# A change to a kernel

A Trainium2 kernel in raw Bass. Each change is traced through the code before it is run; then its result is given, and at the end why.

## The inputs

From the reference program:

~~~python
kernel_name = 'mk_adaln_ffn_d1_seqx_r8_3888e0'
~~~

The reference program's inputs, by name, type and shape:

~~~text
x: float32 [8, 128, 256]
cond_2048: float32 [8, 256]
L0_cond_Wq: float32 [128, 128]
L0_cond_Wk: float32 [128, 128]
L0_cond_Wv: float32 [128, 128]
L0_cond_b: float32 [1]
L0_ffn_w_gate: float32 [1024, 256]
L0_ffn_w_up: float32 [1024, 256]
L0_ffn_w_down: float32 [256, 1024]
L0_ffn_ln_weight: float32 [1024]
~~~

## The kernel

This version passes the check below. Parts that the changes do not touch are left out, as marked.

~~~python
import concourse.bass as bass
from concourse import mybir
from contextlib import ExitStack
B, C, T = 8, 128, 256
NH, DH = 16, 8
I = 1024
P = 128
NHP = NH // 2
QT = T // P
SPLITS = ((0, 0), (0, 1), (0, 2), (1, 0), (1, 1), (2, 0))
SLOTS = 8
MAX_ROWS = slice(5 * SLOTS + 6, 11 * SLOTS, SLOTS)
BIAS_ROWS = slice(5 * SLOTS + 7, 11 * SLOTS, SLOTS)
LOADS = 2 * len(SPLITS) + 2
SCALE = 1.0 / DH ** 0.5
NEG = 1.0e30
EPS = 1e-5
RMS_EPS = 1e-6
QMAX = 127.0
MAGIC = 12582912.0
GROUPS = (0, 1, 3, B)
HEAD_COLS = 2 * (DH + 1)
PAIR_COLS = 2 * HEAD_COLS
BF16_ONES = 1.0019378662109375
LAG = 1
FIRST, LAST = -1, B
QK_SLOTS = {(-1, 0): 3, (-1, 2): 4, (-1, 4): 5, (-1, 7): 6, (0, 7): 7}
V_SLOTS = {(-1, 1): 1, (-1, 3): 2, (-1, 5): 3, (0, 1): 4, (0, 3): 5, (0, 5): 6, (1, 0): 7}
WEIGHT_SUM_SLOTS = {(-1, 4): 0, (-1, 5): 1, (-1, 6): 2, (-1, 7): 3, (1, 3): 4, (1, 7): 5}
WEIGHT_TOTAL_SLOT = (2, 0)
EARLY = (("qk", 1), ("v", 0), ("qk", 2))
ROUNDED_ON_ACT = range(B - 2)
NP_RING = 6
RING = 4
def has(b):
    return 0 <= b < B
def steps(n):
    return range(8 if n < B else 4)
def extra_unit(n, k):
    if (n, k) in QK_SLOTS:
        return "qk", QK_SLOTS[n, k]
    if (n, k) in V_SLOTS:
        return "v", V_SLOTS[n, k]
    if k == 2 and has(n):
        return "rows", 2 * n + 1
    if k == 3 and has(n - 2):
        return "ints", n - 2
    if k == 6 and has(n + 1):
        return "rows", 2 * n + 2
    if (n, k) == WEIGHT_TOTAL_SLOT:
        return "total", 0
    return None
def unit_numbers():
    order = list(EARLY)
    for n in range(FIRST, LAST + 1):
        for k in steps(n):
            pair = 8 * n + k - LAG
            ongoing = 0 <= pair < 8 * B
            names = (("t", 2 * pair) if ongoing else None, extra_unit(n, k), ("t", 2 * pair + 1) if ongoing else None)
            order += [name for name in names if name]
    order.append(("ints", B - 1))
    return {name: u for u, name in enumerate(order)}
def adaln_ffn_kernel(nc, x, cond, wqkT, wvT, att_b, wgT, wuT, wdT, ln_w, out):
    f32 = mybir.dt.float32
    bf16 = mybir.dt.bfloat16
    ALU = mybir.AluOpType
    ACT = mybir.ActivationFunctionType
    AX = mybir.AxisListType
    bias_scr = nc.dram_tensor("bias_scr", (B, 2, 3, T), bf16).ap()
    ctx = ExitStack()
    with ctx:
        def sb(name, shape, dt):
            return ctx.enter_context(nc.sbuf_tensor(name, shape, dt))
        def pb(name, shape, dt):
            return ctx.enter_context(nc.psum_tensor(name, shape, dt))
        def sem(name):
            return ctx.enter_context(nc.semaphore(name))
# ... lines 78 to 87 left out
        idle_rows = sb("idle_rows", [P, 2 * T], bf16)
        ident_f = sb("ident_f", [P, P], f32)
        ident_b = sb("ident_b", [P, P], bf16)
        ones_f = sb("ones_f", [P, P], f32)
        qk_f = sb("qk_f", [P, 4, 2, T], f32)
        qk_r = sb("qk_r", [P, 2, T], f32)
        parts = sb("parts", [P, 2, 2, 3, T], bf16)
        k_st = [sb(f"k_st{r}", [P, NHP, T], bf16) for r in range(RING)]
# ... lines 96 to 100 left out
        nm_rows = sb("nm_rows", [24, 2, QT * P], bf16)
        probs = sb("probs", [P, NP_RING, 2, T], f32)
        y_raw = sb("y_raw", [P, 2, T], f32)
        y_rec = sb("y_rec", [P, 16, 2], f32)
        y_n = sb("y_n", [P, QT, C], f32)
        y_amax = sb("y_amax", [P, B], f32)
        y_step = sb("y_step", [P, B], f32)
        y_qs = sb("y_qs", [P, B], f32)
        y_m = sb("y_m", [P, T], f32)
        ffn_x = sb("ffn_x", [P, QT, B, C], bf16)
        w_f = sb("w_f", [P, 3, 2048], f32)
        w_q = sb("w_q", [P, 3, 2048], bf16)
        w_abs = sb("w_abs", [P, 6], f32)
        w_tot = sb("w_tot", [P, 6], f32)
# ... lines 115 to 137 left out
        h_os = sb("h_os", [P, B], f32)
        h_m = sb("h_m", [P, 2, I], f32)
        h_q = sb("h_q", [P, 2, I], bf16)
        h_T = sb("h_T", [P, 2, 8, P], bf16)
        o_sb = sb("o_sb", [P, 2, T], f32)
        s_ps = pb("s_ps", [P, 2, 2, 2, T], f32)
        t_ps = pb("t_ps", [P, 2, 2, T], f32)
        y_ps = [pb(f"y_ps{r}", [P, 512], f32) for r in range(2)]
        wqk_in = sem("wqk_in")
        wv_in = sem("wv_in")
        x_in = [sem(f"x_in{r}") for r in range(3)]
# ... lines 149 to 170 left out
        parts_step = sem("parts_step")
        s_ready = sem("s_ready")
        unit_ready = sem("unit_ready")
        unit_free = sem("unit_free")
        y_cleared = sem("y_cleared")
        qk0_ready = sem("qk0_ready")
        q0_copied = sem("q0_copied")
        idle_rows_ready = sem("idle_rows_ready")
        s_maxed = sem("s_maxed")
        nm_step = sem("nm_step")
        pv_done = sem("pv_done")
        y_raw_ready = sem("y_raw_ready")
        yT_ready = sem("yT_ready")
        yn_step = sem("yn_step")
        ync_ready = sem("ync_ready")
        yq_scale = sem("yq_scale")
        ym_ready = sem("ym_ready")
        scales_ready = sem("scales_ready")
        gu_ready = sem("gu_ready")
        silu_done = sem("silu_done")
# ... lines 191 to 203 left out
        o_ready = sem("o_ready")
        unit = unit_numbers()
        def t_bank(u):
            return t_ps[:, u % 2].rearrange("p e t -> p (e t)")
        def load_part(queue, b, side, part):
            stack = (q_st, k_st)[side][b % RING]
            for slot in range(len(SPLITS)):
                if SPLITS[slot][side] == part:
                    queue.dma_start(stack[slot::SLOTS], parts[:, b % 2, side, part, :]).then_inc(stack_in[b % RING], 16)
        block = ctx.enter_context(nc.Block())
        @block.sync
        def _(sp):
            def load_x(r):
                b0, b1 = GROUPS[r], GROUPS[r + 1]
                sp.dma_start(x_sb[:, b0:b1, :], x[b0:b1].rearrange("b c t -> c b t")).then_inc(x_in[r], 16)
            def load_mask(r):
                b0, b1 = GROUPS[r], GROUPS[r + 1]
                sp.dma_start(mask_bc[:, b0:b1, :].rearrange("p b t -> p (b t)"),
                             cond[b0:b1].rearrange("b t -> (b t)").partition_broadcast(P)).then_inc(mask_bc_in[r], 16)
            def load_rows(b):
                if b < RING:
                    sp.wait_ge(q_zeroed, b + 1)
                    sp.wait_ge(k_zeroed, b + 1)
                    sp.wait_ge(small_const, 2)
                    sp.dma_start(q_st[b % RING][BIAS_ROWS], ones6[:, :, :].to_broadcast([6, NHP, T]))\
                      .then_inc(stack_in[b % RING], 16)
                else:
                    sp.wait_ge(unit_ready, unit["t", 16 * (b - RING + 1) - 1] + 1)
                    sp.dma_start(q_st[b % RING][MAX_ROWS], zeros6[:, :, :].to_broadcast([6, NHP, T]))\
                      .then_inc(stack_in[b % RING], 16)
            def load_bias(b):
                if b == 0:
                    sp.wait_ge(bias_stored, 16)
                sp.dma_start(k_st[b % RING][BIAS_ROWS],
                             bias_scr[b].rearrange("i k t -> (i k) t").unsqueeze(1).to_broadcast([6, NHP, T]))\
                  .then_inc(stack_in[b % RING], 16)
            def load_high(b, side):
                sp.wait_ge(hi_ready, b + 1)
                load_part(sp, b, side, 0)
            def load_low(b, sides):
                for part in (1, 2):
                    sp.wait_ge(parts_step, 3 * b + 1 + part)
                    for side in sides:
                        load_part(sp, b, side, part)
            def load_max_rows(b, tau):
                g = 2 * b + tau
                sp.wait_ge(unit_free, unit["rows", g] + 1)
                sp.dma_start(q_st[b % RING][MAX_ROWS, 4 * tau:4 * tau + 4, :], nm_rows[:, g % 2, :])\
                  .then_inc(nm_in[g % 2], 16)
            def load_weights(m):
                sp.dma_start(w_f[:, m, :].rearrange("p (a n) -> p a n", a=(2, 2, 8)[m]),
                             (wgT, wuT, wdT)[m].rearrange("(a p) n -> p a n", p=P)).then_inc(w_in[m], 16)
# ... lines 256 to 260 left out
            load_x(1)
            sp.dma_start(wv_sb[:, :], wvT).then_inc(wv_in, 16)
            load_mask(1)
            load_x(2)
            load_rows(0)
            load_high(0, 0)
            sp.wait_ge(bias_step, 7)
            sp.dma_start(bias_scr, bias_parts[:, :, :, :].to_broadcast([B, 2, 3, T])).then_inc(bias_stored, 16)
            load_low(0, (0,))
            load_bias(0)
            load_mask(2)
            load_weights(0)
            for n in range(FIRST, LAST + 1):
                if has(n + 2):
# ... lines 275 to 294 left out
        def _(pool):
# ... lines 296 to 337 left out
                pool.tensor_scalar(part[2], r[1], -1.0, 1.0, ALU.mult, ALU.mult).then_inc(nm_step, 1)
            def split_parts(b):
                lot, qk = parts[:, b % 2], qk_f[:, b % 4]
                pool.wait_ge(unit_free, unit["qk", b] + 1)
                if b in GROUPS:
                    pool.wait_ge(mask_bc_in[GROUPS.index(b)], 16)
                pool.tensor_tensor(qk[:, 1, :], qk[:, 1, :], mask_bc[:, b, :], ALU.mult).then_inc(k_masked, 1)
                pool.wait_ge(k_masked, b + 1)
                if b >= 2:
                    pool.wait_ge(stack_in[(b - 2) % RING], 16 * LOADS * ((b - 2) // RING + 1))
                pool.tensor_scalar(lot[:, :, 0, :], qk, 1.0, 1.0, ALU.mult, ALU.mult).then_inc(hi_ready, 1)
                pool.wait_ge(hi_ready, b + 1)
                pool.wait_ge(parts_step, 3 * b)
                pool.tensor_tensor(qk_r[:, :, :], qk, lot[:, :, 0, :], ALU.subtract).then_inc(parts_step, 1)
                pool.wait_ge(parts_step, 3 * b + 1)
                pool.tensor_scalar(lot[:, :, 1, :], qk_r[:, :, :], 1.0, 1.0, ALU.mult, ALU.mult).then_inc(parts_step, 1)
                pool.wait_ge(parts_step, 3 * b + 2)
                pool.tensor_tensor(lot[:, :, 2, :], qk_r[:, :, :], lot[:, :, 1, :], ALU.subtract)\
                    .then_inc(parts_step, 1)
            def quantize_weights(step):
                m, k = divmod(step, 2)
                if k == 0:
                    pool.wait_ge(wscale_step, 3)
                    pool.wait_ge(abs_done, 6)
                    pool.tensor_scalar(w_f[:, m, :], w_f[:, m, :], w_inv[:, m:m + 1], MAGIC, ALU.mult, ALU.add)\
                        .then_inc(w_rounded, 1)
                else:
                    pool.wait_ge(w_clipped, 2 * m + 2)
                    pool.tensor_scalar(w_q[:, m, :], w_f[:, m, :], 1.0, -MAGIC, ALU.mult, ALU.add)\
                        .then_inc(w_ready, 1)
# ... lines 368 to 379 left out
            def weight_hidden(u):
                b, f = divmod(u, 2)
                pool.wait_ge(hid_done, u + 1)
                if b >= 3:
                    pool.wait_ge(hm_done, b - 2)
                pool.tensor_tensor(hw[:, b % 3, 512 * f:512 * f + 512], hid[:, b % 2, f, :],
                                   ln_bc[:, 512 * f:512 * f + 512], ALU.mult).then_inc(hw_done, 1)
            def hidden_rms(b):
                c = slice(b, b + 1)
                pool.wait_ge(scales_ready, 10 if b == B - 1 else 5)
                pool.wait_ge(sq_done, b + 1)
                pool.tensor_scalar(h_ms[:, c], h_ssq[:, c], u_sq[:, c], RMS_EPS, ALU.mult, ALU.add).then_inc(hs_pool, 1)
                pool.wait_ge(hs_pool, 4 * b + 1)
                pool.tensor_tensor(h_rs[:, c], h_ms[:, c], half_neg[:, :], ALU.pow).then_inc(hs_pool, 1)
                pool.wait_ge(hs_pool, 4 * b + 2)
                pool.tensor_scalar(h_lim[:, c], h_ms[:, c], h_rs[:, c], u_eps[:, c], ALU.mult, ALU.mult)\
                    .then_inc(hs_pool, 1)
                pool.tensor_tensor(h_kr[:, c], h_rs[:, c], u_down[:, c], ALU.mult).then_inc(hs_pool, 1)
# ... lines 398 to 411 left out
        def _(act):
            def take(name):
                act.wait_ge(unit_ready, unit[name] + 1)
                return t_bank(unit[name])
            def exponentials(t):
                src = take(("t", t))
                if t >= NP_RING:
                    act.wait_ge(pv_done, (t - NP_RING) // 2 + 1)
                act.activation(probs[:, t % NP_RING].rearrange("p e t -> p (e t)"), src, ACT.Exp, scale=SCALE)\
                   .then_inc(unit_free, 1)
            def copy_qk(b):
                src = take(("qk", b))
                if b >= 4:
                    act.wait_ge(parts_step, 3 * (b - 4) + 1)
                act.activation(qk_f[:, b % 4].rearrange("p a t -> p (a t)"), src, ACT.Copy).then_inc(unit_free, 1)
            def place_values(b):
                src = take(("v", b))
                vv = src[:, 0:QT * C].rearrange("p (a s d) -> p a s d", s=2, d=DH)
                dst = v_pad[:, b].rearrange("p k a (s n) -> p (k a) s n", s=2)
                act.activation(dst[:, :, :, 0:DH], vv, ACT.Copy).then_inc(unit_free, 1)
            def copy_max_rows(g):
                src = take(("rows", g))
                if g >= 2:
                    act.wait_ge(nm_in[g % 2], 16 * (g // 2))
                act.activation(nm_rows[:, g % 2, :], src.bitcast(bf16)[0:24, 0:QT * P], ACT.Copy).then_inc(unit_free, 1)
            def quantize_y(b):
                act.wait_ge(yq_scale, 3 * b + 3)
                if b:
                    act.wait_ge(unit_ready, unit["ints", b - 1] + 1)
                act.activation(y_m[:, :], y_ps[b % 2][:, 0:T], ACT.Copy, bias=MAGIC, scale=y_qs[:, b:b + 1])\
                    .then_inc(ym_ready, 1)
            def copy_y_ints(b):
                src = take(("ints", b))
                act.activation(ffn_x[:, :, b, :], src[:, 0:T].rearrange("p (a c) -> p a c", a=QT), ACT.Copy, bias=-MAGIC)\
                    .then_inc(unit_free, 1)
            def copy_y(b):
                act.wait_ge(pv_done, 8 * (b + 1))
                if b:
                    act.wait_ge(yT_ready, b)
                act.activation(y_raw[:, :, :].rearrange("p a t -> p (a t)"), y_ps[b % 2][:, :], ACT.Copy)\
                    .then_inc(y_raw_ready, 1)
            def sum_weights(q):
                m, part = divmod(q, 2)
                if part == 0:
                    act.wait_ge(w_in[m], 16)
                if q:
                    act.wait_ge(abs_done, q)
                act.activation(hid_sq[:, :], w_f[:, m, 1024 * part:1024 * part + 1024], ACT.Abs,
                               accum_out=w_abs[:, q:q + 1]).then_inc(abs_done, 1)
# ... lines 461 to 472 left out
            for n in range(FIRST, LAST + 1):
                for k in steps(n):
# ... lines 475 to 477 left out
                        copy_y(n - 1)
                    if ongoing:
                        exponentials(2 * pair)
                    if k == 0 and has(n - 2):
                        quantize_y(n - 2)
                    if (n, k) in QK_SLOTS:
                        copy_qk(QK_SLOTS[n, k])
                    if (n, k) in V_SLOTS:
# ... lines 486 to 491 left out
                        copy_max_rows(2 * n + 2)
                    if (n, k) == WEIGHT_TOTAL_SLOT:
                        src = take(("total", 0))
                        act.activation(w_tot[:, :], src[:, 0:6], ACT.Copy).then_inc(unit_free, 1)
                    if ongoing:
                        exponentials(2 * pair + 1)
                    if (n, k) in WEIGHT_SUM_SLOTS:
                        sum_weights(WEIGHT_SUM_SLOTS[n, k])
            def silu_unit(u):
                b, f = divmod(u, 2)
                if u == 0:
                    act.wait_ge(scales_ready, 5)
                if b == B - 1:
                    act.wait_ge(scales_ready, 10)
                act.wait_ge(gu_ready, u + 1)
                if u >= 2:
                    act.wait_ge(hid_done, u - 1)
                act.activation(silu_g[:, f, :], s_ps[:, f, 0].rearrange("p a t -> p (a t)"), ACT.Silu,
                               scale=g_scale[:, b:b + 1]).then_inc(silu_done, 1)
            def square_hidden(b):
                act.wait_ge(hid_done, 2 * b + 2)
                if b:
                    act.wait_ge(sq_done, b)
                act.activation(hid_sq[:, :], hid[:, b % 2].rearrange("p f n -> p (f n)"), ACT.Square,
                               accum_out=h_ssq[:, b:b + 1]).then_inc(sq_done, 1)
            def round_hidden(b):
                act.wait_ge(hm_done, b + 1)
                if b >= 2:
                    act.wait_ge(hT_ready, b - 1)
                act.activation(h_q[:, b % 2, :], h_m[:, b % 2, :], ACT.Copy, bias=-MAGIC).then_inc(hq_done, 1)
            def copy_hidden_t(b):
                act.wait_ge(hT_ready, b + 1)
                if b >= 2:
                    act.wait_ge(down_ready, b - 1)
                act.activation(h_T[:, b % 2].rearrange("p a t -> p (a t)"),
                               t_ps[:, b % 2].rearrange("p e t -> p (e t)").bitcast(bf16), ACT.Copy)\
                    .then_inc(hT_copied, 1)
# ... lines 529 to 546 left out
        def _(dve):
            def clear_stacks(r):
                dve.memset(q_st[r][:, :, :].rearrange("p h t -> p (h t)").bitcast(f32), 0.0).then_inc(q_zeroed, 1)
                dve.memset(k_st[r][:, :, :].rearrange("p h t -> p (h t)").bitcast(f32), BF16_ONES).then_inc(k_zeroed, 1)
            clear_stacks(0)
            for r in range(2):
                dve.memset(y_ps[r][:, :], 0.0).then_inc(y_cleared, 1)
            blocks = v_pad[:, :, :, :, :].rearrange("p b k a n -> p (b k a) n")
            dve.memset(blocks[:, :, DH + 1:HEAD_COLS], 0.0).then_inc(v_zeroed, 1)
            heads = v_pad[:, :, :, :, :].rearrange("p b k a (s n) -> p (b k a s) n", s=2)
            dve.memset(heads[:, :, DH:DH + 1], 1.0).then_inc(v_zeroed, 1)
            lot, qk = parts[:, 0], qk_f[:, 0]
            dve.wait_ge(qk0_ready, 2)
# ... lines 560 to 570 left out
            for r in range(1, RING):
                clear_stacks(r)
            def mean_weights():
                dve.wait_ge(unit_free, unit["total", 0] + 1)
                dve.tensor_reduce(w_sums[:, :], w_tot[:, :].rearrange("p (m q) -> p m q", q=2), AX.X, ALU.add)\
                   .then_inc(wscale_step, 1)
                dve.wait_ge(wscale_step, 1)
                dve.tensor_scalar(w_mean[:, :], w_sums[:, :], 1.0 / (I * T), EPS, ALU.mult, ALU.max)\
                   .then_inc(wscale_step, 1)
                dve.wait_ge(wscale_step, 2)
                dve.reciprocal(w_inv[:, :], w_mean[:, :]).then_inc(wscale_step, 1)
            def normalize_y(b):
                y = y_ps[b % 2][:, :].rearrange("p (a n) -> p a n", n=32)[:, :, 0:2 * (DH + 1)]
                y = y.rearrange("p a (s n) -> p a s n", s=2)
                dve.wait_ge(yT_ready, b + 1)
                dve.reciprocal(y_rec[:, :, :].unsqueeze(3), y[:, :, :, DH:DH + 1]).then_inc(yn_step, 1)
                dve.wait_ge(yn_step, 2 * b + 1)
                if b:
                    dve.wait_ge(ync_ready, b)
                dve.tensor_tensor(y_n[:, :, :].rearrange("p q (a s d) -> p (q a) s d", s=2, d=DH), y[:, :, :, 0:DH],
                                  y_rec[:, :, :].unsqueeze(3).to_broadcast([P, 16, 2, DH]), ALU.mult).then_inc(yn_step, 1)
            def scale_y(b):
                dve.wait_ge(ync_ready, b + 1)
                dve.tensor_reduce(y_amax[:, b:b + 1], y_ps[b % 2][:, 0:T], AX.X, ALU.max,
                                  apply_absolute_value=True).then_inc(yq_scale, 1)
                dve.wait_ge(yq_scale, 3 * b + 1)
                dve.tensor_scalar(y_step[:, b:b + 1], y_amax[:, b:b + 1], EPS, 1.0 / QMAX, ALU.max, ALU.mult)\
                   .then_inc(yq_scale, 1)
                dve.wait_ge(yq_scale, 3 * b + 2)
                dve.reciprocal(y_qs[:, b:b + 1], y_step[:, b:b + 1]).then_inc(yq_scale, 1)
            def clip_weights(m, half):
                if half == 0:
                    dve.wait_ge(w_rounded, m + 1)
                w = w_f[:, m, 1024 * half:1024 * half + 1024]
                dve.tensor_scalar(w, w, MAGIC + 1.0, MAGIC - 1.0, ALU.min, ALU.max).then_inc(w_clipped, 1)
            for n in range(FIRST, LAST + 1):
                for k in steps(n):
                    if 4 <= n < 7 and k in (1, 4):
                        clip_weights(n - 4, k // 4)
                    if (n, k) == (2, 1):
                        mean_weights()
                    if k == 5 and has(n - 1):
                        normalize_y(n - 1)
                    if k == 7 and has(n - 1):
                        scale_y(n - 1)
                    if has(n + 1):
                        b = n + 1
# ... lines 618 to 625 left out
            def scale_tokens(g):
                c = slice(0, B - 1) if g == 0 else slice(B - 1, B)
                dve.tensor_scalar(g_scale[:, c], y_step[:, c], w_mean[:, 0:1], None, ALU.mult).then_inc(scales_ready, 1)
                dve.tensor_scalar(u_scale[:, c], y_step[:, c], w_mean[:, 1:2], None, ALU.mult).then_inc(scales_ready, 1)
                dve.wait_ge(scales_ready, 5 * g + 2)
                dve.scalar_tensor_tensor(out=u_sq[:, c], in0=u_scale[:, c], scalar=1.0 / I, in1=u_scale[:, c],
                                         op0=ALU.mult, op1=ALU.mult).then_inc(scales_ready, 1)
                dve.tensor_scalar(u_down[:, c], u_scale[:, c], w_mean[:, 2:3], None, ALU.mult).then_inc(scales_ready, 1)
                dve.tensor_scalar(u_tmp[:, c], u_scale[:, c], 1.0 / EPS, None, ALU.mult).then_inc(u_tmp_done, 1)
                dve.wait_ge(u_tmp_done, g + 1)
                dve.reciprocal(u_eps[:, c], u_tmp[:, c]).then_inc(scales_ready, 1)
            def gate_times_up(u):
                b, f = divmod(u, 2)
                dve.wait_ge(silu_done, u + 1)
                if b >= 2:
                    dve.wait_ge(hw_done, u - 3)
                    dve.wait_ge(sq_done, b - 1)
                dve.tensor_tensor(hid[:, b % 2, f, :], silu_g[:, f, :], s_ps[:, f, 1].rearrange("p a t -> p (a t)"),
                                  ALU.mult).then_inc(hid_done, 1)
            def hidden_maximum(b):
                dve.wait_ge(hw_done, 2 * b + 2)
                dve.tensor_reduce(h_amax[:, b:b + 1], hw[:, b % 3, :], AX.X, ALU.max, apply_absolute_value=True)\
                   .then_inc(amax_done, 1)
# ... lines 649 to 667 left out
            def add_residual(b):
                dve.wait_ge(down_ready, b + 1)
                dve.wait_ge(os_done, b + 1)
                if b >= 2:
                    dve.wait_ge(out_done[b % 2], 16 * (b // 2))
                dve.scalar_tensor_tensor(out=o_sb[:, b % 2, :], in0=y_ps[b % 2][:, 0:T], scalar=h_os[:, b:b + 1],
                                         in1=x_sb[:, b, :], op0=ALU.mult, op1=ALU.add).then_inc(o_ready, 1)
            scale_tokens(0)
            normalize_y(B - 1)
# ... lines 677 to 702 left out
        def _(pe):
            def give(name):
                u = unit[name]
                if u >= 2:
                    pe.wait_ge(unit_free, u - 1)
                return t_bank(u)
            def add_weight_sums():
                dst = give(("total", 0))
                pe.wait_ge(small_const, 4)
                pe.wait_ge(abs_done, 6)
                pe.matmul(dst[:, 0:6], ones_f[:, :], w_abs[:, :], start=True, stop=True).then_inc(unit_ready, 1)
            def project_qk(b):
                dst = give(("qk", b))
                if b in GROUPS:
                    pe.wait_ge(x_in[GROUPS.index(b)], 16)
                for side in range(2):
                    last = pe.matmul(dst[:, side * T:side * T + T], wqk_sb[:, side, :], x_sb[:, b, :],
                                     start=True, stop=True)
                last.then_inc(unit_ready, 1)
            def project_v(b):
                dst = give(("v", b))
                if b == 0:
                    pe.wait_ge(wv_in, 16)
                for kt in range(QT):
                    last = pe.matmul(dst[:, kt * C:kt * C + C], x_sb[:, b, kt * P:kt * P + P], wv_sb[:, :],
                                     start=True, stop=True)
                last.then_inc(unit_ready, 1)
            def scores(b, k, i, e):
                v, qt = divmod(k, 2)
                c = 8 * b + k
                if i == 0 and e == 0:
                    if k == 0:
                        pe.wait_ge(stack_in[b % RING], 16 * LOADS * (b // RING + 1))
                    if c >= 2:
                        pe.wait_ge(s_maxed, c - 1)
                hp = 2 * v + e
                rows = slice(64 * i, 64 * i + 64)
                mm = pe.matmul(s_ps[:, c % 2, i, e, :], q_st[b % RING][rows, hp, qt * P:qt * P + P],
                               k_st[b % RING][rows, hp, :], start=True, stop=True)
                if i == 1 and e == 1:
                    mm.then_inc(s_ready, 1)
            def scores_t(pair, i, e):
# ... lines 745 to 750 left out
                    pe.wait_ge(nm_in[g % 2], 16 * (g // 2 + 1))
                u = unit["t", t]
                if e == 0:
                    pe.wait_ge(unit_free, u - 1)
                rows = slice(64 * i, 64 * i + 64)
                mm = pe.matmul(t_ps[:, u % 2, e, :], k_st[b % RING][rows, hp, kt * P:kt * P + P],
                               q_st[b % RING][rows, hp, :], start=True, stop=True)
                if e == 1:
                    mm.then_inc(unit_ready, 1)
            def values(pair):
                b, w = divmod(pair, 8)
                v, kt = divmod(w, 2)
                tau, s = divmod(v, 2)
                pe.wait_ge(unit_free, unit["t", 2 * pair + 1] + 1)
                if pair == 0:
                    pe.wait_ge(y_cleared, 2)
                    pe.wait_ge(v_zeroed, 2)
                if w == 0 and b >= 2:
                    pe.wait_ge(ym_ready, b - 1)
                for e in range(2):
                    for i in range(2):
                        j = 2 * i + e
                        a = 4 * tau + 2 * i + e
                        last = pe.matmul(y_ps[b % 2][32 * j:32 * j + HEAD_COLS, tau * T:tau * T + T],
                                         v_pad[:, b, kt, a, (DH + 1) * s:(DH + 1) * s + HEAD_COLS],
                                         probs[:, (2 * pair + 1 - i) % NP_RING, e, :],
                                         start=(s == 0 and kt == 0), stop=(s == 1 and kt == 1))
                last.then_inc(pv_done, 1)
            def transpose_maxes(g):
                dst = give(("rows", g)).bitcast(bf16)
                pe.wait_ge(ident_ready, 4)
                pe.wait_ge(nm_step, 5 * g + 5)
                for qt in range(QT):
                    last = pe.transpose(dst[0:24, qt * P:qt * P + P],
                                        nm_parts[:, qt].rearrange("p i k h -> p (i k h)"), ident_b[:, :])
                last.then_inc(unit_ready, 1)
            def y_to_positions(b):
                pe.wait_ge(y_raw_ready, b + 1)
                for qt in range(QT):
                    for tau in range(2):
                        a = 2 * qt + tau
                        last = pe.transpose(y_ps[b % 2][:, a * P:a * P + P], y_raw[:, tau, qt * P:qt * P + P],
                                            ident_f[:, :])
                last.then_inc(yT_ready, 1)
            def y_to_channels(b):
                pe.wait_ge(yn_step, 2 * b + 2)
                for qt in range(QT):
                    last = pe.transpose(y_ps[b % 2][:, qt * P:qt * P + P], y_n[:, qt, :], ident_f[:, :])
                last.then_inc(ync_ready, 1)
            def y_ints_to_positions(b):
                dst = give(("ints", b))
                pe.wait_ge(ym_ready, b + 1)
                for tt in range(QT):
                    last = pe.transpose(dst[:, tt * P:tt * P + P], y_m[:, tt * P:tt * P + P], ident_f[:, :])
                last.then_inc(unit_ready, 1)
            def keep_array_busy(times):
                for _ in range(times):
                    pe.matmul(s_ps[:, 1, 0].rearrange("p e t -> p (e t)"), idle_rows[:, 0:P], idle_rows[:, :],
                              start=True, stop=True)
            pe.wait_ge(idle_rows_ready, 1)
            keep_array_busy(5)
# ... lines 812 to 822 left out
            for n in range(FIRST, LAST + 1):
                for k in steps(n):
# ... lines 825 to 844 left out
                        y_to_channels(n - 1)
                    if (n, k) == WEIGHT_TOTAL_SLOT:
                        add_weight_sums()
                    if 0 <= pair - 2 < 8 * B:
                        values(pair - 2)
                    for e in range(2):
                        if has(n + 1):
                            scores(n + 1, k, 1, e)
                        if ongoing:
                            scores_t(pair, 0, e)
            def gate_and_up(u):
                b, f = divmod(u, 2)
                if u == 0:
                    pe.wait_ge(w_ready, 2)
                    pe.wait_ge(s_maxed, 8 * B)
                pe.wait_ge(unit_free, unit["ints", b] + 1)
                if u >= 2:
                    pe.wait_ge(hid_done, u - 1)
                for m in range(2):
                    for a in range(QT):
                        last = pe.matmul(s_ps[:, f, m].rearrange("p a t -> p (a t)"), ffn_x[:, a, b, :],
                                         w_q[:, m, a * I + 512 * f:a * I + 512 * f + 512],
                                         start=(a == 0), stop=(a == QT - 1))
                last.then_inc(gu_ready, 1)
            def transpose_hidden(b):
                pe.wait_ge(hq_done, b + 1)
                if b == 0:
                    pe.wait_ge(unit_free, len(unit))
                if b >= 2:
                    pe.wait_ge(hT_copied, b - 1)
                dst = t_ps[:, b % 2].rearrange("p e t -> p (e t)").bitcast(bf16)
                for c in range(8):
                    last = pe.transpose(dst[:, c * P:c * P + P], h_q[:, b % 2, c * P:c * P + P], ident_b[:, :])
                last.then_inc(hT_ready, 1)
            def down(b):
                pe.wait_ge(hT_copied, b + 1)
                if b == 0:
                    pe.wait_ge(w_ready, 3)
                if b < 2:
                    pe.wait_ge(ym_ready, B - 1 + b)
                if b >= 2:
                    pe.wait_ge(o_ready, b - 1)
                for c in range(8):
                    last = pe.matmul(y_ps[b % 2][:, 0:T], h_T[:, b % 2, c, :], w_q[:, 2, c * T:c * T + T],
                                     start=(c == 0), stop=(c == 7))
                last.then_inc(down_ready, 1)
            gate_and_up(0)
            y_to_positions(B - 1)
# ... lines 893 to 907 left out
_INS = ["x", "cond", "wqkT", "wvT", "att_b", "wgT", "wuT", "wdT", "ln_w"]
def kernel(x, cond_2048, L0_cond_Wq, L0_cond_Wk, L0_cond_Wv, L0_cond_b, L0_ffn_w_gate, L0_ffn_w_up,
# ... lines 910 to 913 left out
    def by_row_order(w):
        w = np.asarray(w).reshape(2, 2, 2, 2, DH, C)
        return np.ascontiguousarray(w.transpose(5, 1, 4, 0, 3, 2).reshape(C, C))
    def t(w):
        return np.ascontiguousarray(np.asarray(w).T)
# ... lines 919 to 923 left out
    for name, a in zip(_INS, given):
        arrays["in_" + name] = a
        args.append(nc.dram_tensor("in_" + name, a.shape, mybir.dt.from_np(a.dtype), kind="ExternalInput").ap())
    out = nc.dram_tensor("out_0", (B, C, T), mybir.dt.float32, kind="ExternalOutput").ap()
# ... lines 928 to 930 left out
~~~

## The check

Each version is built for the chip and then run in the instruction-level simulator with its race detector on. The run must end, and the outputs must be finite and agree with the reference within bounds. A version can fail by a data race, a semaphore race, a deadlock, NaN or inf, wrong values, a read of memory that it has not written, or a refusal by the build. The simulator fills memory that was never written with NaN and refuses most reads of bytes that still belong to an earlier tile. The race detector takes semaphore waits and drains, with what follows from them, as order. Queue order serves between TensorE's matmuls and transposes, except in the row-tile case below; on another engine it does not order a compute instruction's write after an earlier compute instruction's read, whatever the distance. It also counts as data races, when nothing orders them, two engines on one PSUM bank and 32-partition quadrant, reads included; two matmuls from different row tiles of one tiling mode into one bank and quadrant; and two Pool instructions in which different Q7 cores both read or both write the same 16 partitions, the cores being counted from each operand's start partition. A wait on an engine's compute instruction covers its earlier compute instructions. Most reads of SBUF or PSUM bytes last written under another tensor's name are refused, padding included.

## Change 1, to the kernel above

~~~diff
--- before.py
+++ after.py
@@ -24,41 +24,47 @@
 BF16_ONES = 1.0019378662109375
 LAG = 1
 FIRST, LAST = -1, B
-QK_SLOTS = {(-1, 0): 3, (-1, 2): 4, (-1, 4): 5, (-1, 7): 6, (0, 7): 7}
-V_SLOTS = {(-1, 1): 1, (-1, 3): 2, (-1, 5): 3, (0, 1): 4, (0, 3): 5, (0, 5): 6, (1, 0): 7}
+QK_SLOTS = {(-1, 3): 3, (-1, 5): 4, (-1, 7): 5, (0, 4): 6, (0, 7): 7}
+V_SLOTS = {(-1, 1): 1, (-1, 2): 2, (-1, 4): 3, (0, 1): 4, (0, 3): 5, (0, 5): 6, (1, 0): 7}
+VALUES_AT = ((4,), (5, 6), (7,), (), (0,), (1,), (2,), (3,))
+T_BANKS = 3
 WEIGHT_SUM_SLOTS = {(-1, 4): 0, (-1, 5): 1, (-1, 6): 2, (-1, 7): 3, (1, 3): 4, (1, 7): 5}
 WEIGHT_TOTAL_SLOT = (2, 0)
 EARLY = (("qk", 1), ("v", 0), ("qk", 2))
 ROUNDED_ON_ACT = range(B - 2)
-NP_RING = 6
+NP_RING = 8
 RING = 4
 def has(b):
     return 0 <= b < B
 def steps(n):
     return range(8 if n < B else 4)
-def extra_unit(n, k):
+def extra_units(n, k):
+    names = []
     if (n, k) in QK_SLOTS:
-        return "qk", QK_SLOTS[n, k]
+        names.append(("qk", QK_SLOTS[n, k]))
     if (n, k) in V_SLOTS:
-        return "v", V_SLOTS[n, k]
+        names.append(("v", V_SLOTS[n, k]))
     if k == 2 and has(n):
-        return "rows", 2 * n + 1
+        names.append(("rows", 2 * n + 1))
     if k == 3 and has(n - 2):
-        return "ints", n - 2
+        names.append(("ints", n - 2))
+    if k == 4 and has(n - 1):
+        names.append(("ypos", n - 1))
     if k == 6 and has(n + 1):
-        return "rows", 2 * n + 2
+        names.append(("rows", 2 * n + 2))
+    if k == 6 and has(n - 1):
+        names.append(("ych", n - 1))
     if (n, k) == WEIGHT_TOTAL_SLOT:
-        return "total", 0
-    return None
+        names.append(("total", 0))
+    return names
 def unit_numbers():
     order = list(EARLY)
     for n in range(FIRST, LAST + 1):
         for k in steps(n):
             pair = 8 * n + k - LAG
             ongoing = 0 <= pair < 8 * B
-            names = (("t", 2 * pair) if ongoing else None, extra_unit(n, k), ("t", 2 * pair + 1) if ongoing else None)
-            order += [name for name in names if name]
-    order.append(("ints", B - 1))
+            order += [("t", 2 * pair)] * ongoing + extra_units(n, k) + [("t", 2 * pair + 1)] * ongoing
+    order += [("ypos", B - 1), ("ych", B - 1), ("ints", B - 1)]
     return {name: u for u, name in enumerate(order)}
 def adaln_ffn_kernel(nc, x, cond, wqkT, wvT, att_b, wgT, wuT, wdT, ln_w, out):
     f32 = mybir.dt.float32
@@ -141,8 +147,8 @@
         h_T = sb("h_T", [P, 2, 8, P], bf16)
         o_sb = sb("o_sb", [P, 2, T], f32)
         s_ps = pb("s_ps", [P, 2, 2, 2, T], f32)
-        t_ps = pb("t_ps", [P, 2, 2, T], f32)
-        y_ps = [pb(f"y_ps{r}", [P, 512], f32) for r in range(2)]
+        t_ps = pb("t_ps", [P, T_BANKS, 2, T], f32)
+        y_ps = pb("y_ps", [P, 512], f32)
         wqk_in = sem("wqk_in")
         wv_in = sem("wv_in")
         x_in = [sem(f"x_in{r}") for r in range(3)]
@@ -171,8 +177,7 @@
         parts_step = sem("parts_step")
         s_ready = sem("s_ready")
         unit_ready = sem("unit_ready")
-        unit_free = sem("unit_free")
-        y_cleared = sem("y_cleared")
+        unit_free = [sem(f"unit_free{r}") for r in range(T_BANKS)]
         qk0_ready = sem("qk0_ready")
         q0_copied = sem("q0_copied")
         idle_rows_ready = sem("idle_rows_ready")
@@ -180,11 +185,8 @@
         nm_step = sem("nm_step")
         pv_done = sem("pv_done")
         y_raw_ready = sem("y_raw_ready")
-        yT_ready = sem("yT_ready")
         yn_step = sem("yn_step")
-        ync_ready = sem("ync_ready")
         yq_scale = sem("yq_scale")
-        ym_ready = sem("ym_ready")
         scales_ready = sem("scales_ready")
         gu_ready = sem("gu_ready")
         silu_done = sem("silu_done")
@@ -204,7 +206,12 @@
         o_ready = sem("o_ready")
         unit = unit_numbers()
         def t_bank(u):
-            return t_ps[:, u % 2].rearrange("p e t -> p (e t)")
+            return t_ps[:, u % T_BANKS].rearrange("p e t -> p (e t)")
+        down_ps = [y_ps, t_bank(2)]
+        def freed(name):
+            return unit_free[unit[name] % T_BANKS]
+        def wait_taken(engine, name):
+            engine.wait_ge(freed(name), unit[name] // T_BANKS + 1)
         def load_part(queue, b, side, part):
             stack = (q_st, k_st)[side][b % RING]
             for slot in range(len(SPLITS)):
@@ -247,7 +254,7 @@
                         load_part(sp, b, side, part)
             def load_max_rows(b, tau):
                 g = 2 * b + tau
-                sp.wait_ge(unit_free, unit["rows", g] + 1)
+                wait_taken(sp, ("rows", g))
                 sp.dma_start(q_st[b % RING][MAX_ROWS, 4 * tau:4 * tau + 4, :], nm_rows[:, g % 2, :])\
                   .then_inc(nm_in[g % 2], 16)
             def load_weights(m):
@@ -261,13 +268,13 @@
             load_x(1)
             sp.dma_start(wv_sb[:, :], wvT).then_inc(wv_in, 16)
             load_mask(1)
-            load_x(2)
             load_rows(0)
             load_high(0, 0)
             sp.wait_ge(bias_step, 7)
             sp.dma_start(bias_scr, bias_parts[:, :, :, :].to_broadcast([B, 2, 3, T])).then_inc(bias_stored, 16)
             load_low(0, (0,))
             load_bias(0)
+            load_x(2)
             load_mask(2)
             load_weights(0)
             for n in range(FIRST, LAST + 1):
@@ -338,7 +345,7 @@
                 pool.tensor_scalar(part[2], r[1], -1.0, 1.0, ALU.mult, ALU.mult).then_inc(nm_step, 1)
             def split_parts(b):
                 lot, qk = parts[:, b % 2], qk_f[:, b % 4]
-                pool.wait_ge(unit_free, unit["qk", b] + 1)
+                wait_taken(pool, ("qk", b))
                 if b in GROUPS:
                     pool.wait_ge(mask_bc_in[GROUPS.index(b)], 16)
                 pool.tensor_tensor(qk[:, 1, :], qk[:, 1, :], mask_bc[:, b, :], ALU.mult).then_inc(k_masked, 1)
@@ -418,37 +425,40 @@
                 if t >= NP_RING:
                     act.wait_ge(pv_done, (t - NP_RING) // 2 + 1)
                 act.activation(probs[:, t % NP_RING].rearrange("p e t -> p (e t)"), src, ACT.Exp, scale=SCALE)\
-                   .then_inc(unit_free, 1)
+                   .then_inc(freed(("t", t)), 1)
             def copy_qk(b):
                 src = take(("qk", b))
                 if b >= 4:
                     act.wait_ge(parts_step, 3 * (b - 4) + 1)
-                act.activation(qk_f[:, b % 4].rearrange("p a t -> p (a t)"), src, ACT.Copy).then_inc(unit_free, 1)
+                act.activation(qk_f[:, b % 4].rearrange("p a t -> p (a t)"), src, ACT.Copy)\
+                   .then_inc(freed(("qk", b)), 1)
             def place_values(b):
                 src = take(("v", b))
                 vv = src[:, 0:QT * C].rearrange("p (a s d) -> p a s d", s=2, d=DH)
                 dst = v_pad[:, b].rearrange("p k a (s n) -> p (k a) s n", s=2)
-                act.activation(dst[:, :, :, 0:DH], vv, ACT.Copy).then_inc(unit_free, 1)
+                act.activation(dst[:, :, :, 0:DH], vv, ACT.Copy).then_inc(freed(("v", b)), 1)
             def copy_max_rows(g):
                 src = take(("rows", g))
                 if g >= 2:
                     act.wait_ge(nm_in[g % 2], 16 * (g // 2))
-                act.activation(nm_rows[:, g % 2, :], src.bitcast(bf16)[0:24, 0:QT * P], ACT.Copy).then_inc(unit_free, 1)
+                act.activation(nm_rows[:, g % 2, :], src.bitcast(bf16)[0:24, 0:QT * P], ACT.Copy)\
+                   .then_inc(freed(("rows", g)), 1)
             def quantize_y(b):
                 act.wait_ge(yq_scale, 3 * b + 3)
                 if b:
                     act.wait_ge(unit_ready, unit["ints", b - 1] + 1)
-                act.activation(y_m[:, :], y_ps[b % 2][:, 0:T], ACT.Copy, bias=MAGIC, scale=y_qs[:, b:b + 1])\
-                    .then_inc(ym_ready, 1)
+                src = take(("ych", b))
+                act.activation(y_m[:, :], src[:, 0:T], ACT.Copy, bias=MAGIC, scale=y_qs[:, b:b + 1])\
+                    .then_inc(freed(("ych", b)), 1)
             def copy_y_ints(b):
                 src = take(("ints", b))
                 act.activation(ffn_x[:, :, b, :], src[:, 0:T].rearrange("p (a c) -> p a c", a=QT), ACT.Copy, bias=-MAGIC)\
-                    .then_inc(unit_free, 1)
+                    .then_inc(freed(("ints", b)), 1)
             def copy_y(b):
                 act.wait_ge(pv_done, 8 * (b + 1))
                 if b:
-                    act.wait_ge(yT_ready, b)
-                act.activation(y_raw[:, :, :].rearrange("p a t -> p (a t)"), y_ps[b % 2][:, :], ACT.Copy)\
+                    act.wait_ge(unit_ready, unit["ypos", b - 1] + 1)
+                act.activation(y_raw[:, :, :].rearrange("p a t -> p (a t)"), y_ps[:, :], ACT.Copy)\
                     .then_inc(y_raw_ready, 1)
             def sum_weights(q):
                 m, part = divmod(q, 2)
@@ -492,7 +502,7 @@
                         copy_max_rows(2 * n + 2)
                     if (n, k) == WEIGHT_TOTAL_SLOT:
                         src = take(("total", 0))
-                        act.activation(w_tot[:, :], src[:, 0:6], ACT.Copy).then_inc(unit_free, 1)
+                        act.activation(w_tot[:, :], src[:, 0:6], ACT.Copy).then_inc(freed(("total", 0)), 1)
                     if ongoing:
                         exponentials(2 * pair + 1)
                     if (n, k) in WEIGHT_SUM_SLOTS:
@@ -549,8 +559,6 @@
                 dve.memset(q_st[r][:, :, :].rearrange("p h t -> p (h t)").bitcast(f32), 0.0).then_inc(q_zeroed, 1)
                 dve.memset(k_st[r][:, :, :].rearrange("p h t -> p (h t)").bitcast(f32), BF16_ONES).then_inc(k_zeroed, 1)
             clear_stacks(0)
-            for r in range(2):
-                dve.memset(y_ps[r][:, :], 0.0).then_inc(y_cleared, 1)
             blocks = v_pad[:, :, :, :, :].rearrange("p b k a n -> p (b k a) n")
             dve.memset(blocks[:, :, DH + 1:HEAD_COLS], 0.0).then_inc(v_zeroed, 1)
             heads = v_pad[:, :, :, :, :].rearrange("p b k a (s n) -> p (b k a s) n", s=2)
@@ -571,7 +579,7 @@
             for r in range(1, RING):
                 clear_stacks(r)
             def mean_weights():
-                dve.wait_ge(unit_free, unit["total", 0] + 1)
+                wait_taken(dve, ("total", 0))
                 dve.tensor_reduce(w_sums[:, :], w_tot[:, :].rearrange("p (m q) -> p m q", q=2), AX.X, ALU.add)\
                    .then_inc(wscale_step, 1)
                 dve.wait_ge(wscale_step, 1)
@@ -580,18 +588,21 @@
                 dve.wait_ge(wscale_step, 2)
                 dve.reciprocal(w_inv[:, :], w_mean[:, :]).then_inc(wscale_step, 1)
             def normalize_y(b):
-                y = y_ps[b % 2][:, :].rearrange("p (a n) -> p a n", n=32)[:, :, 0:2 * (DH + 1)]
+                u = unit["ypos", b]
+                y = t_bank(u).rearrange("p (a n) -> p a n", n=32)[:, :, 0:2 * (DH + 1)]
                 y = y.rearrange("p a (s n) -> p a s n", s=2)
-                dve.wait_ge(yT_ready, b + 1)
+                dve.wait_ge(unit_ready, u + 1)
                 dve.reciprocal(y_rec[:, :, :].unsqueeze(3), y[:, :, :, DH:DH + 1]).then_inc(yn_step, 1)
-                dve.wait_ge(yn_step, 2 * b + 1)
+                dve.wait_ge(yn_step, b + 1)
                 if b:
-                    dve.wait_ge(ync_ready, b)
+                    dve.wait_ge(unit_ready, unit["ych", b - 1] + 1)
                 dve.tensor_tensor(y_n[:, :, :].rearrange("p q (a s d) -> p (q a) s d", s=2, d=DH), y[:, :, :, 0:DH],
-                                  y_rec[:, :, :].unsqueeze(3).to_broadcast([P, 16, 2, DH]), ALU.mult).then_inc(yn_step, 1)
+                                  y_rec[:, :, :].unsqueeze(3).to_broadcast([P, 16, 2, DH]), ALU.mult)\
+                   .then_inc(freed(("ypos", b)), 1)
             def scale_y(b):
-                dve.wait_ge(ync_ready, b + 1)
-                dve.tensor_reduce(y_amax[:, b:b + 1], y_ps[b % 2][:, 0:T], AX.X, ALU.max,
+                u = unit["ych", b]
+                dve.wait_ge(unit_ready, u + 1)
+                dve.tensor_reduce(y_amax[:, b:b + 1], t_bank(u)[:, 0:T], AX.X, ALU.max,
                                   apply_absolute_value=True).then_inc(yq_scale, 1)
                 dve.wait_ge(yq_scale, 3 * b + 1)
                 dve.tensor_scalar(y_step[:, b:b + 1], y_amax[:, b:b + 1], EPS, 1.0 / QMAX, ALU.max, ALU.mult)\
@@ -670,7 +681,7 @@
                 dve.wait_ge(os_done, b + 1)
                 if b >= 2:
                     dve.wait_ge(out_done[b % 2], 16 * (b // 2))
-                dve.scalar_tensor_tensor(out=o_sb[:, b % 2, :], in0=y_ps[b % 2][:, 0:T], scalar=h_os[:, b:b + 1],
+                dve.scalar_tensor_tensor(out=o_sb[:, b % 2, :], in0=down_ps[b % 2][:, 0:T], scalar=h_os[:, b:b + 1],
                                          in1=x_sb[:, b, :], op0=ALU.mult, op1=ALU.add).then_inc(o_ready, 1)
             scale_tokens(0)
             normalize_y(B - 1)
@@ -703,8 +714,8 @@
         def _(pe):
             def give(name):
                 u = unit[name]
-                if u >= 2:
-                    pe.wait_ge(unit_free, u - 1)
+                if u >= T_BANKS:
+                    pe.wait_ge(unit_free[u % T_BANKS], u // T_BANKS)
                 return t_bank(u)
             def add_weight_sums():
                 dst = give(("total", 0))
@@ -751,9 +762,9 @@
                     pe.wait_ge(nm_in[g % 2], 16 * (g // 2 + 1))
                 u = unit["t", t]
                 if e == 0:
-                    pe.wait_ge(unit_free, u - 1)
+                    pe.wait_ge(unit_free[u % T_BANKS], u // T_BANKS)
                 rows = slice(64 * i, 64 * i + 64)
-                mm = pe.matmul(t_ps[:, u % 2, e, :], k_st[b % RING][rows, hp, kt * P:kt * P + P],
+                mm = pe.matmul(t_ps[:, u % T_BANKS, e, :], k_st[b % RING][rows, hp, kt * P:kt * P + P],
                                q_st[b % RING][rows, hp, :], start=True, stop=True)
                 if e == 1:
                     mm.then_inc(unit_ready, 1)
@@ -761,17 +772,17 @@
                 b, w = divmod(pair, 8)
                 v, kt = divmod(w, 2)
                 tau, s = divmod(v, 2)
-                pe.wait_ge(unit_free, unit["t", 2 * pair + 1] + 1)
+                for i in range(2):
+                    wait_taken(pe, ("t", 2 * pair + i))
                 if pair == 0:
-                    pe.wait_ge(y_cleared, 2)
                     pe.wait_ge(v_zeroed, 2)
-                if w == 0 and b >= 2:
-                    pe.wait_ge(ym_ready, b - 1)
+                if w == 0 and b:
+                    pe.wait_ge(y_raw_ready, b)
                 for e in range(2):
                     for i in range(2):
                         j = 2 * i + e
                         a = 4 * tau + 2 * i + e
-                        last = pe.matmul(y_ps[b % 2][32 * j:32 * j + HEAD_COLS, tau * T:tau * T + T],
+                        last = pe.matmul(y_ps[32 * j:32 * j + HEAD_COLS, tau * T:tau * T + T],
                                          v_pad[:, b, kt, a, (DH + 1) * s:(DH + 1) * s + HEAD_COLS],
                                          probs[:, (2 * pair + 1 - i) % NP_RING, e, :],
                                          start=(s == 0 and kt == 0), stop=(s == 1 and kt == 1))
@@ -785,27 +796,28 @@
                                         nm_parts[:, qt].rearrange("p i k h -> p (i k h)"), ident_b[:, :])
                 last.then_inc(unit_ready, 1)
             def y_to_positions(b):
+                dst = give(("ypos", b))
                 pe.wait_ge(y_raw_ready, b + 1)
                 for qt in range(QT):
                     for tau in range(2):
                         a = 2 * qt + tau
-                        last = pe.transpose(y_ps[b % 2][:, a * P:a * P + P], y_raw[:, tau, qt * P:qt * P + P],
-                                            ident_f[:, :])
-                last.then_inc(yT_ready, 1)
+                        last = pe.transpose(dst[:, a * P:a * P + P], y_raw[:, tau, qt * P:qt * P + P], ident_f[:, :])
+                last.then_inc(unit_ready, 1)
             def y_to_channels(b):
-                pe.wait_ge(yn_step, 2 * b + 2)
+                dst = give(("ych", b))
+                wait_taken(pe, ("ypos", b))
                 for qt in range(QT):
-                    last = pe.transpose(y_ps[b % 2][:, qt * P:qt * P + P], y_n[:, qt, :], ident_f[:, :])
-                last.then_inc(ync_ready, 1)
+                    last = pe.transpose(dst[:, qt * P:qt * P + P], y_n[:, qt, :], ident_f[:, :])
+                last.then_inc(unit_ready, 1)
             def y_ints_to_positions(b):
                 dst = give(("ints", b))
-                pe.wait_ge(ym_ready, b + 1)
+                wait_taken(pe, ("ych", b))
                 for tt in range(QT):
                     last = pe.transpose(dst[:, tt * P:tt * P + P], y_m[:, tt * P:tt * P + P], ident_f[:, :])
                 last.then_inc(unit_ready, 1)
             def keep_array_busy(times):
                 for _ in range(times):
-                    pe.matmul(s_ps[:, 1, 0].rearrange("p e t -> p (e t)"), idle_rows[:, 0:P], idle_rows[:, :],
+                    pe.matmul(y_ps[:, :], idle_rows[:, 0:P], idle_rows[:, :],
                               start=True, stop=True)
             pe.wait_ge(idle_rows_ready, 1)
             keep_array_busy(5)
@@ -845,8 +857,11 @@
                         y_to_channels(n - 1)
                     if (n, k) == WEIGHT_TOTAL_SLOT:
                         add_weight_sums()
-                    if 0 <= pair - 2 < 8 * B:
-                        values(pair - 2)
+                    for w in VALUES_AT[k]:
+                        if has(n - (k < 3)):
+                            values(8 * (n - (k < 3)) + w)
+                    if n < 0:
+                        keep_array_busy(2)
                     for e in range(2):
                         if has(n + 1):
                             scores(n + 1, k, 1, e)
@@ -857,7 +872,7 @@
                 if u == 0:
                     pe.wait_ge(w_ready, 2)
                     pe.wait_ge(s_maxed, 8 * B)
-                pe.wait_ge(unit_free, unit["ints", b] + 1)
+                wait_taken(pe, ("ints", b))
                 if u >= 2:
                     pe.wait_ge(hid_done, u - 1)
                 for m in range(2):
@@ -869,7 +884,8 @@
             def transpose_hidden(b):
                 pe.wait_ge(hq_done, b + 1)
                 if b == 0:
-                    pe.wait_ge(unit_free, len(unit))
+                    for r in range(T_BANKS):
+                        pe.wait_ge(unit_free[r], len(range(r, len(unit), T_BANKS)))
                 if b >= 2:
                     pe.wait_ge(hT_copied, b - 1)
                 dst = t_ps[:, b % 2].rearrange("p e t -> p (e t)").bitcast(bf16)
@@ -880,12 +896,11 @@
                 pe.wait_ge(hT_copied, b + 1)
                 if b == 0:
                     pe.wait_ge(w_ready, 3)
-                if b < 2:
-                    pe.wait_ge(ym_ready, B - 1 + b)
+                    pe.wait_ge(y_raw_ready, B)
                 if b >= 2:
                     pe.wait_ge(o_ready, b - 1)
                 for c in range(8):
-                    last = pe.matmul(y_ps[b % 2][:, 0:T], h_T[:, b % 2, c, :], w_q[:, 2, c * T:c * T + T],
+                    last = pe.matmul(down_ps[b % 2][:, 0:T], h_T[:, b % 2, c, :], w_q[:, 2, c * T:c * T + T],
                                      start=(c == 0), stop=(c == 7))
                 last.then_inc(down_ready, 1)
             gate_and_up(0)
~~~

### Trace

1. The diff, in order.
 - Slot tables: QK_SLOTS and V_SLOTS shift; VALUES_AT and T_BANKS = 3 are new; NP_RING goes from 6 to 8.
 - `extra_units` returns a list, with new units ("ypos", b) at k == 4 and ("ych", b) at k == 6; `unit_numbers` ends with ypos, ych, ints of B-1.
 - PSUM: t_ps has 3 banks, y_ps is one tile.
 - Semaphores: unit_free becomes three, one per bank; y_cleared, yT_ready, ync_ready and ym_ready go.
 - Helpers `down_ps`, `freed` and `wait_taken` are new.
 - SP: load_x(2) moves later; load_max_rows uses wait_taken. Pool: split_parts does too.
 - ACT: each consumer increments its bank's semaphore; quantize_y reads ych's bank and frees it; copy_y reads the single y_ps.
 - DVE: y_ps memsets are removed; normalize_y and scale_y read unit banks; add_residual reads down_ps.
 - PE: give, scores_t, values, the three y transposes, the idle matmuls, the loop's values calls, gate_and_up, transpose_hidden and down follow.

2. PSUM space. s_ps is 2·2·2·256·4 = 8 KiB, four banks. t_ps is 3·2·256·4 = 6 KiB, three banks. y_ps is 2 KiB, one bank. The total is 8 banks, all of PSUM, and each t_bank is exactly one bank. It fits. The probs ring grows by 2·2·256·4 = 4 KiB per partition. The full SBUF total cannot be formed from the printed lines.

3. Does copy_y now read unwritten y_ps rows? values writes partitions 32j to 32j+17 only, and the memsets are gone. `pe.matmul(y_ps[:, :], idle_rows[:, 0:P], idle_rows[:, :]` writes 128 partitions by 512 columns after idle_rows_ready, five times at the start and twice per step of n = -1. These precede values on the PE. Rows 18 to 31 of each quadrant keep that product, and normalize_y drops them through `[:, :, 0:2 * (DH + 1)]`. The first values matmul of each tau has start=True, so the idle data is not added. The one-bank reuse is also guarded: w == 0 with b > 0 waits `y_raw_ready, b`, which is copy_y(b-1). This closes.

4. Values order. k = 4, 5, 6, 7 give w = 0, 1, 2, 3 of b = n; the next n gives w = 4 at k = 0, 5 and 6 at k = 1, and 7 at k = 2. For n = 8, k = 0 to 3 finishes b = 7. Pair 8n+w is scored at step 8n+w+1, before its values in each case (w = 6: step 7, values at step 9). exponentials(t) waits pv_done for pair p-4; on the PE that pair's values come at step p at the latest, and the scores of p at step p+1. The ring of 8 closes.

5. load_x(2) comes later, and project_qk(3) at (-1, 3) waits x_in[2]. The load stands behind load_low(0, (0,)), which needs block 0's parts, and behind bias_stored. In the printed lines none of those waits on block 3, so no loop shows. The code that makes block 0's parts is partly left out.

6. Unit numbers by hand. EARLY takes 0 to 2. n = -1 adds v1, v2, qk3, v3, qk4, rows0, qk5: 3 to 9. n = 0:
 - k1: 10 to 12; k2: 13 to 15; k3: 16 to 18; k4: 19 to 21
 - k5: 22 to 24; k6: 25 to 27; k7: t12 28, qk7 29, t13 30

 n = 1:
 - k0: t14 31, v7 32, t15 33; k1: 34, 35; k2: t18 36, rows3 37, t19 38; k3: 39, 40
 - k4: t22 41, ypos0 42, t23 43; k5: t24 44, t25 45
 - k6: t26 46, rows4 47, ych0 48, t27 49; k7: t28 50, t29 51

7. Is ypos0 (unit 42, bank 0) freed before its bank's next user, t25 (unit 45)? The PE waits unit_free[0] ≥ 15. The 15th increment is normalize_y(0) on DVE at (1, 5). DVE reaches it after its step-4 work, whose scores the PE issued in step 4. normalize_y precedes DVE's own step-5 score block, so it needs nothing from behind t25. The increments on one bank come from ACT and DVE, but each bank's next unit is produced only after the last release, so the counts stay ordered. This closes.

8. Is ych0 (unit 48, bank 0) freed before its bank's next user, t29 (unit 51)? The PE runs `pe.wait_ge(unit_free[u % T_BANKS], u // T_BANKS)` with u = 51, so it waits unit_free[0] ≥ 17. Units 0, 3, ..., 48 are exactly 17 units, so ych0's own release is needed. That release is the `.then_inc(freed(("ych", b)), 1)` in quantize_y. scale_y on DVE reads the bank but increments only yq_scale.

9. Where does ACT run quantize_y(0)? The printed line is `if k == 0 and has(n - 2): quantize_y(n - 2)`, so at (2, 0), after exponentials(30). Before that, ACT must run the end of step (1, 7), where pair = 14: `exponentials(2 * pair + 1)` is exponentials(29). Its take waits `unit_ready, unit[name] + 1` = 52. Unit 51's increment comes from the matmul of t29 with e == 1, which stands behind the wait in step 8. So:
 - PE: t29 waits for unit_free[0] = 17, which only quantize_y(0) can give.
 - ACT: quantize_y(0) stands behind exponentials(29), which waits for t29.

10. Could a left-out line break the cycle? scores_t is partly left out, so the map from i to t is unseen. However, values reads `(2 * pair + 1 - i)`, and both exponentials of pair 14 precede quantize_y(0) whatever the map. The bank counts follow from `unit_numbers`, which is printed whole. The only release of ych is in quantize_y, and its printed call is at k == 0; the remaining ACT hole lies after that call inside the step. Nothing else can supply the 17th count: unit 51's own release needs unit 51. In the old code ych lived in y_ps[b % 2], outside the unit ring, so the late quantize_y held up no score bank.

11. Remaining places. In transpose_hidden each bank's full count matches `len(range(r, len(unit), T_BANKS))`. down_ps[1] is t_bank(2), while hidden transposes use banks 0 and 1 only, and that full-count wait precedes down. At the tail, ypos, ych and ints of B-1 are consecutive and land on distinct banks. These look sound but lie past the stop.

12. Weighing. No printed access before step (1, 7) is unordered or unwritten. The cycle of steps 8 and 9 holds on every schedule, at the first ych unit. DVE, Pool and SP will then stall behind the PE and ACT. The forecast is a deadlock: PE at unit 51 and ACT at exponentials(29) wait for each other.

Verdict before the run: it deadlocks (chance of passing: 3 in 100).

### Result

The version deadlocked.

~~~text
DeadlockException: Deadlock detected!
simulate(): machine quiescent with 12 timeline(s) still parked — deadlock:
  Core 0: PE waits for ACT, ACT waits for PE.
  Core 0: PE is stuck at I-2230 (Matmult, kernel.py:767): unit_free0 (Sem139) is 16 and must be >= 17. ACT I-843 (Activation, kernel.py:427) would add 1, but comes 1 instruction after I-842, where ACT is stuck; 45 more instructions would add to it.
  Core 0: ACT is stuck at I-842 (EventSemaphore, just before kernel.py:427): unit_ready (Sem138) is 51 and must be >= 52. PE I-2232 (Matmult, kernel.py:767) would add 1, but comes 2 instructions after I-2230, where PE is stuck; 132 more instructions would add to it.
  Core 0: SP is stuck at I-163 (DMACopy, kernel.py:258): unit_free1 (Sem140) is 17 and must be >= 20. ACT I-848 (Activation, kernel.py:427) would add 1, but comes 4 instructions after I-842, where ACT is stuck; 43 more instructions would add to it.
  Core 0: DVE is stuck at I-1436 (TensorReduce, kernel.py:636): s_ready (Sem137) is 23 and must be >= 24. PE I-2231 (Matmult, kernel.py:751) would add 1, but comes 1 instruction after I-2230, where PE is stuck; 40 more instructions would add to it.
  Core 0: PL is stuck at I-405 (EventSe
~~~

## Trying a fix

Steps 8 and 9 found this: the message's unit_free0 16 against 17 and unit_ready 51 against 52 are their two waits. The repair can place quantize_y(0) before exponentials(29); k == 7 does so, after scale_y's inputs exist.

~~~diff
--- before.py
+++ after.py
@@ -489,6 +489,6 @@
                     if ongoing:
                         exponentials(2 * pair)
-                    if k == 0 and has(n - 2):
-                        quantize_y(n - 2)
+                    if k == 7 and has(n - 1):
+                        quantize_y(n - 1)
                     if (n, k) in QK_SLOTS:
                         copy_qk(QK_SLOTS[n, k])
~~~

quantize_y(0) now follows exponentials(28), unit 50, and needs only scale_y(0), which DVE runs at (1, 7) before that step's scores. So unit_free0 reaches 17 before unit 51. Every block keeps ych three units before its t29, and blocks 0 to 6 are still covered once. ints(b - 1) precedes at (b + 1, 3), so y_m is free. The left-out tail with ypos, ych and down_ps is the main remaining risk. Chance of passing: 85 in 100.

The patched version passed the check.

The pass confirms that the moved call ends the deadlock and that the left-out tail holds in the simulator; the patched version was not run on a chip. It cures the fault. In exchange, ACT waits for `scale_y` before the step's second exponential. The forecast's "Every block keeps ych three units before its t29" is false: t29 stands three units after block 0's ych only. For blocks 0 to 6 that unit is t(16b + 29), and block 7's ych is followed by ints, the last unit.

## Why change 1 failed

In one in-order ring, a bank's release must not stand on its engine behind a wait for that bank's next unit. This follows from the PE's waits in `give` and `scores_t`, from `take` and from the order of ACT's calls. Before the change, the transposed y lay in `y_ps[b % 2]`, and its reuse waited on `ym_ready`, so a late `quantize_y` held no score bank. A chip would stop too, though that is not run: the Trainium skill on debugging hangs lists unsatisfiable semaphore waits as a cause.

The trace in hindsight. The verdict before the run was right, and steps 8 and 9 decided it. Step 10 has one false statement: "the remaining ACT hole lies after that call inside the step". Another omission stands before `copy_y(n - 1)` in the same step, so the printed lines did not rule out an earlier call there; the stop itself settles it. Step 5 leaned on left-out code for block 0's parts. The failing run reached unit 51, so neither the later `load_x(2)` nor the ypos release of step 7 blocked block 0. The tail of step 11 was reached only by the patched version, which passed.

To carry over. When a buffer moves into a shared in-order ring of banks, find the next unit on its bank and check that the releasing engine reaches the release before any wait that needs that next unit.
